# A change to a kernel

A Trainium2 kernel in raw Bass. Each change is traced through the code before it is run; then its result is given, and at the end why.

## The inputs

From the reference program:

~~~python
kernel_name = 'mk_lm_tower_d1_tok_ids512_r4_483175'
~~~

The reference program's inputs, by name, type and shape:

~~~text
x: int32 [2, 1024]
L0_tok_emb_table: float32 [125, 128]
L0_tok_conv_w: float32 [128, 4, 2]
L0_attn_Wq: float32 [512, 128]
L0_attn_Wk: float32 [512, 128]
L0_attn_Wv: float32 [512, 128]
L0_attn_Wo: float32 [128, 512]
L0_ffn_ln_g: float32 [128]
L0_ffn_ln_b: float32 [128]
L0_ffn_attn_w: float32 [128, 128]
L0_ffn_attn_b: float32 [128]
L0_ffn_gate_w: float32 [8, 128]
L0_ffn_fc1_w: float32 [8, 512, 128]
L0_ffn_fc1_b: float32 [8, 512]
L0_ffn_fc2_w: float32 [8, 128, 512]
L0_ffn_fc2_b: float32 [8, 128]
L0_ffn_next_w: float32 [128, 128]
L0_ffn_next_b: float32 [128]
~~~

## The kernel

This version passes the check below. Parts that the changes do not touch are left out, as marked.

~~~python
from contextlib import ExitStack
import concourse.bass as bass
from concourse import mybir
F32 = mybir.dt.float32
F32R = mybir.dt.float32r
I32 = mybir.dt.int32
ALU = mybir.AluOpType
ACT = mybir.ActivationFunctionType
AX = mybir.AxisListType
C = 128
B, S = 2, 1024
HEADS, D = 8, 64
PAIRS = HEADS // 2
STEPS = B * PAIRS
CHUNK = 128
NCH = B * S // CHUNK
KCH = S // CHUNK
GROUP = 4
NG = NCH // GROUP
E, HID = 8, 512
HC = HID // 128
DUOS = B * E // 2
TAPS = 2
EPS = 1e-5
SCALE = float(D) ** -0.5
BANK = 512
SLOTS = 3
UNITS = 2 * KCH
PARTS = KCH
TILES = KCH
CONV_BANK = (0, 1, 6, 7)
MAXES = [(v, qc, keys) for v in range(STEPS) for qc in range(KCH) for keys in range(2)]
AHEAD = 12
ROW_COUNT = 16 * 2 * GROUP
WARM_START = 7
IDS_BANK = (4, 5, 6, 7)
VOCAB_ROWS = 128
EARLY_EXPERTS, LATE_EXPERTS = range(4), range(4, E)
LATE_FEATURES = ("features",)
PROLOGUE = ([("k", 0), ("q", 0)] + [("max", *m) for m in MAXES[:6]] + [LATE_FEATURES]
            + [("max", *m) for m in MAXES[6:AHEAD]])
VALUES_BEHIND = {("q", 0): (0, 1), ("max", *MAXES[2]): (2, 3, 4, 5), ("max", *MAXES[5]): (6, 7),
                 ("max", *MAXES[7]): (8, 9, 10, 11), ("max", *MAXES[10]): (12, 13, 14, 15)}
EXP_TABLE_BEHIND = ("max", *MAXES[6])
FFN_ITEMS = {(STEPS - 1, 0): [("wo",)], (STEPS - 1, 3): [("nt",)], (STEPS - 1, 5): [("xa",)], (STEPS - 1, 6): [("last den", 0)]}
PREFILLED = (2, 4, 6)
UNFILLED = ((0, 2, 0), (STEPS - 1, 4, 0), (STEPS - 1, 4, 1))
def units_of(s, part):
    return [(s, 2 * (part % 4) + i, part // 4) for i in range(2)]
def beside_values(s, part):
    items = []
    if part == 0 and s + 1 < STEPS:
        items += [("k", s + 1), ("q", s + 1)]
    if part == 3 and s > 0:
        items.append(("den", s - 1))
    return items + FFN_ITEMS.get((s, part), [])
def part_items(s, part):
    maxes = [("max", *m) for m in MAXES[AHEAD + 2 * (s * PARTS + part):][:2]]
    items = maxes[:1]
    items += [("exp", *u) for u in units_of(s, part)] + maxes[1:]
    beside = beside_values(s, part)
    items += beside
    if part % 4 < 3:
        items.append(("fill", *units_of(s, part + 1)[0]))
    if s > 0 or part > 0:
        items += [("pv", *u) for u in units_of(*divmod(s * PARTS + part - 1, PARTS))]
    if part == 0 and s > 0:
        items.append(("o", s - 1, 1))
    if part == 4:
        items += [("o", s, 0)] * (s + 1 < STEPS) + [("inv", s - 1)] * (s > 0)
    if s == STEPS - 1 and part in (1, 2, 3):
        items.append(("norms", part))
    return items
def step_items(s):
    items = [item for part in range(PARTS) for item in part_items(s, part)]
    if s == STEPS - 1:
        items += [("join",)] + [("pv", *u) for u in units_of(s, PARTS - 1)] + [("hidden",), ("last den", 1)]
    return items
NO_SLOT = ("join", "hidden", "pv", "o", "inv", "norms", "fill")
def numbered(items, first):
    n = first
    for item in items:
        if item[0] in NO_SLOT:
            yield item, None
        else:
            yield item, n
            n += 1
STEP_ITEMS = [step_items(s) for s in range(STEPS)]
FIRST = [len(PROLOGUE)]
for items_of_step in STEP_ITEMS:
    FIRST.append(FIRST[-1] + len([i for i in items_of_step if i[0] not in NO_SLOT]))
ALL_ITEMS = PROLOGUE + [i for items_of_step in STEP_ITEMS for i in items_of_step if i[0] not in NO_SLOT]
FIRST_SLOT, LATE_SLOT, SUMS_SLOT = ((FIRST[-1] - 3 + i) % SLOTS for i in range(3))
def unit(s, kc, half):
    return s * UNITS + half * KCH + kc
WHOLE_SLOT = ("exp", "max", "k", "q")
FILLED = [item[1:] for n, item in enumerate(ALL_ITEMS)
          if item[0] == "exp" and item[2] in PREFILLED and item[1:] not in UNFILLED and ALL_ITEMS[n - SLOTS][0] in WHOLE_SLOT]
def filled_up_to(turn):
    return len([u for u in FILLED if 2 * u[0] + u[2] <= turn])
def tile_added(s, kc):
    return s // 2 * (KCH - 1) + (kc - 1 if kc > 1 else kc + 1)
def sums_made(s, half):
    return s // 2 * (KCH - 1) + (KCH - 3 if (s, half) == (STEPS - 1, 1) else KCH - 1)
def build(nc, x, tables, w_in, wo_in, small_in, next_b, fc_in, out):
    VOCAB = VOCAB_ROWS
    with ExitStack() as ctx:
        def sem(name):
            return ctx.enter_context(nc.semaphore(name))
        def sb(name, shape, dt=F32, scope=ctx):
            return scope.enter_context(nc.sbuf_tensor(name, shape, dt))
        slots = [ctx.enter_context(nc.psum_tensor(f"slot{i}", [128, 2 * BANK], F32)) for i in range(SLOTS)]
        acc_o = ctx.enter_context(nc.psum_tensor("acc_o", [128, 2 * BANK], F32))
        def bank(k):
            t = slots[k // 2] if k < 2 * SLOTS else acc_o
            return t[:, (k % 2) * BANK:(k % 2 + 1) * BANK]
        ident = sb("ident", [128, 128])
# ... lines 118 to 122 left out
        table_warmer = sb("table_warmer", [128, 2])
        woT = sb("woT", [128, PAIRS, C])
        small = sb("small", [128, 2 * C + 43])
        next_b_row = sb("next_b_row", [128, C])
# ... lines 127 to 139 left out
        with ExitStack() as att:
# ... lines 141 to 146 left out
            def operands(p, scope):
                return [sb(f"{name}{p}", [128, S], F32R, scope) for name in ("q_round", "q_rest", "k_round", "k_rest", "max_rows_of")]
# ... lines 149 to 154 left out
            with ExitStack() as early:
                xR = sb("xR", [C, B * S], F32R, early)
                xL = sb("xL", [C, B * S], F32R, early)
                q_round, q_rest, k_round, k_rest, max_rows_of = zip(operands(0, early), odd_operands)
                wR = sb("wR", [C, 2, PAIRS, 2 * D], F32R, early)
                wL = sb("wL", [C, 2, PAIRS, 2 * D], F32R, early)
            fc_late = sb("fc_late", [128, E - len(EARLY_EXPERTS), 2, HC, C], F32, att)
            xaT = sb("xaT", [C, B * S], F32, att)
# ... lines 163 to 174 left out
        PAD = 2 * NCH * C
        onehot = flat[:, PAD:PAD + B * (S + 1)].rearrange("p (b n) -> p b n", b=B)
        ids_rows = residual[0:NG, 0:GROUP, :].rearrange("p t c -> p (t c)")
        ids_whole, row_select = xL[0:NG, 0:BANK], xL[0:NG, BANK:BANK + NG]
        vflat = v_all[:, :, :, :].rearrange("p s k d -> p (s k d)")
# ... lines 180 to 182 left out
        def expert(e):
            return fc_early[:, e] if e in EARLY_EXPERTS else fc_late[:, e - LATE_EXPERTS[0]]
# ... lines 185 to 195 left out
        conv_filled, h0_made, residual_made = sem("conv_filled"), sem("h0_made"), sem("residual_made")
        xt_filled, x_rounded, x_rest = sem("xt_filled"), sem("x_rounded"), sem("x_rest")
        v_filled, v_sb = sem("v_filled"), sem("v_sb")
        x_stats, x_aggr, x_std, x_rstd, x_normed = (sem(n) for n in ("x_stats", "x_aggr", "x_std", "x_rstd", "x_normed"))
# ... lines 200 to 230 left out
        def release(item):
# ... lines 232 to 234 left out
            if kind in "qk":
                return split, 2 * item[1] + (1 if kind == "k" else 2)
            if kind == "max":
                return maxed, MAXES.index(item[1:]) + 1
            if kind == "features":
                return x_rest, NG
            if kind == "wo":
                return h1_made, 2
            if kind == "nt":
                return normT_made, 1
            if kind == "xa":
                return xa_made, 2
            return (inverted, STEPS + item[1]) if kind == "last den" else (den_copied, item[1] + 1)
        def head_rows(h):
            return slice(h * D, (h + 1) * D)
        last_pair = sums[STEPS % 2][0]
        duo_slots, late_slot = (slots[FIRST_SLOT], slots[SUMS_SLOT]), slots[LATE_SLOT]
        rows_dram = nc.dram_tensor("rows_scratch", [2, 2, BANK], F32, kind="Internal").ap()
        inv_dram = nc.dram_tensor("inv_scratch", [128, 2 * S // 128], F32, kind="Internal").ap()
# ... lines 254 to 256 left out
        def _(sp):
# ... lines 258 to 263 left out
            def spread(s):
                sp.wait_ge(den_copied, s + 1)
                sp.dma_start(den_flat[:, :], den_sb[0:128:32, :]).then_inc(den_spread, 16)
                sp.wait_ge(inverted, s + 1)
                sp.dma_start(inv_dram[:, :], inv_flat[:, :]).then_inc(inv_stored, 16)
                sp.wait_ge(inv_stored, s * 16 + 16)
                if s > 0:
                    sp.wait_ge(normalised, s)
                for h in range(2):
                    sp.dma_start(inv_sb[h * D:(h + 1) * D, :],
                                 inv_dram[h * 64:(h + 1) * 64, :].rearrange("(a p) n -> a (p n)", a=1)
                                 .partition_broadcast(D).rearrange("p a n -> p (a n)")).then_inc(inv_loaded, 16)
            def max_rows(v, half):
                i = 2 * v + half
                if i > 0:
                    sp.wait_ge(max_joined, GROUP + i)
                if i > 0:
                    sp.wait_ge(rows_loaded, ROW_COUNT * i)
                for c in range(GROUP):
                    qc = half * GROUP + c
                    if i == 0:
                        sp.wait_ge(max_joined, c + 1)
# ... lines 286 to 297 left out
            def load_experts(which, loaded):
                for e in which:
                    sp.dma_start(expert(e), fc_in[e]).then_inc(loaded, 16)
# ... lines 301 to 303 left out
            for s in range(STEPS):
                max_rows(s, 1)
                if s > 0:
                    spread(s - 1)
                if s + 1 < STEPS:
                    max_rows(s + 1, 0)
                if s == PAIRS:
                    sp.wait_ge(pv_done, unit(PAIRS, 0, 0))
                if s in (PAIRS, PAIRS + 1):
                    load_experts(early[s % PAIRS * 2:][:2], fc_loaded[0])
                elif s == STEPS - 2:
                    sp.wait_ge(split, 2 * STEPS)
                    load_experts(late[:2], fc_loaded[1])
            load_experts(late[2:], fc_loaded[1])
            for d in range(DUOS):
                if d < DUOS - 1:
                    sp.wait_ge(out_made, d + 1)
                else:
                    sp.wait_ge(last_out_made, 1)
                sp.dma_start(out_d[d // (DUOS // B), d % (DUOS // B)], out_sb[d % 2]).then_inc(out_stored[d % 2], 16)
            for stored in out_stored:
                sp.wait_ge(stored, 16 * DUOS // 2)
        @block.tensor
        def _(pe):
            def keep_warm(count, to):
                for _ in range(count):
                    pe.matmul(to[:, 0:128], ident[:, :], ident[:, :], start=True, stop=True)
            pe.wait_ge(consts_made, 1)
            keep_warm(WARM_START, bank(2))
            pe.wait_ge(ids_made, 1)
            for g in range(NG):
                pe.matmul(bank(IDS_BANK[g]), row_select[:, g:g + 1].broadcast_to([NG, 128]), ids_whole,
                          start=True, stop=True).then_inc(ids_spread, 1)
            pe.wait_ge(tables_loaded, 16)
            pe.matmul(bank(3)[:, 0:TAPS * C], embT, convT, start=True, stop=True).then_inc(folded_ready, 1)
            def conv(b):
                for g in range(b * NG // B, (b + 1) * NG // B):
                    pe.wait_ge(onehot_made, (g + 2) if b == 0 else NG + 1)
                    for j in range(GROUP):
                        c0 = (g * GROUP + j) * CHUNK - b * S
                        for t in range(TAPS):
                            last = pe.matmul(bank(CONV_BANK[g])[:, j * C:(j + 1) * C], onehot[:, b, c0 + t:c0 + t + CHUNK],
                                             folded[:, t * C:(t + 1) * C], start=(t == 0), stop=(t == TAPS - 1))
                    last.then_inc(conv_filled, 1)
            pe.wait_ge(folded_sb, 1)
            conv(0)
            conv(1)
            def x_to_features(g, to):
                for j in range(GROUP):
                    last = pe.transpose(to[:, j * CHUNK:(j + 1) * CHUNK], x1[:, g * GROUP + j, :], ident[:, :])
                return last
            def values(t):
                if t == 0:
                    pe.wait_ge(wv_rest, 1)
                    pe.wait_ge(h0_made, NG)
                elif t == KCH:
                    pe.wait_ge(x_rest, NG)
                if t >= 2:
                    pe.wait_ge(v_sb, t - 1)
                rows = slice(t * CHUNK, (t + 1) * CHUNK)
                for i, (xs, ws) in enumerate(((xR, wvR), (xL, wvR), (xR, wvL))):
                    last = pe.matmul(bank(6 + t % 2), xs[:, rows], ws[:, :], start=(i == 0), stop=(i == 2))
                last.then_inc(v_filled, 1)
            for g in range(NG // B):
                pe.wait_ge(x_normed, GROUP * (g + 1))
                x_to_features(g, bank(CONV_BANK[g])).then_inc(xt_filled, 1)
            def prep_item(item, slot):
                kind = item[0]
                if kind != "features":
                    v = item[1]
                    p = v % 2
                if kind in "qk":
                    w = "qk".index(kind)
                    for half in range(2):
                        if v == 0 and kind == "k":
                            pe.wait_ge(x_rest, half + 1)
                        cols = slice(v // PAIRS * S + half * BANK, v // PAIRS * S + (half + 1) * BANK)
                        for i, (ws, xs) in enumerate(((wR, xR), (wL, xR), (wR, xL))):
                            last = pe.matmul(slot[:, half * BANK:(half + 1) * BANK], ws[:, w, v % PAIRS, :], xs[:, cols],
                                             start=(i == 0), stop=(i == 2))
                elif kind == "features":
                    pe.wait_ge(x_late_normed, 1)
                    for g in range(NG // B, NG):
                        last = x_to_features(g, slot[:, g % (NG // B) * BANK:(g % (NG // B) + 1) * BANK])
                else:
                    _, _, qc, half = item
                    if qc == 0 and half == 0:
                        pe.wait_ge(rounded, 2 * v + 2)
                    for h in range(2):
                        last = pe.matmul(slot[:, h * BANK:(h + 1) * BANK],
                                         q_round[p][head_rows(h), qc * CHUNK:(qc + 1) * CHUNK],
                                         k_round[p][head_rows(h), half * BANK:(half + 1) * BANK], start=True, stop=True)
                last.then_inc(filled, 1)
            def wo_half(b, half, slot):
                for j in range(half * GROUP, (half + 1) * GROUP):
                    for r in range(PAIRS):
                        last = pe.matmul(slot[:, j * C:(j + 1) * C], attn_out[:, b * PAIRS + r, j * CHUNK:(j + 1) * CHUNK],
                                         woT[:, r, :], start=(r == 0), stop=(r == PAIRS - 1))
                return last
            def norm_transposed(b, slot):
                pe.wait_ge(n2_made, KCH * (b + 1))
                for j in range(KCH):
                    last = pe.transpose(slot[:, j * CHUNK:(j + 1) * CHUNK], normed2[:, j, :], ident[:, :])
                return last
            def xa_half(b, half, slot):
                cols = slice(half * BANK, (half + 1) * BANK)
                if half == 0:
                    pe.wait_ge(normT_made, b + 1)
                    pe.wait_ge(n1_made, KCH * (b + 1))
                pe.matmul(slot[:, cols], attn_wT, normT[:, cols], start=True, stop=False, skip_group_check=True)
                for j in range(half * GROUP, (half + 1) * GROUP):
                    last = pe.matmul(slot[:, j * CHUNK:(j + 1) * CHUNK], h1n[:, j, :], ident[:, :],
                                     start=False, stop=True, skip_group_check=True)
                return last
            def ffn_item(item, slot):
                kind = item[0]
                if kind == "wo":
                    pe.wait_ge(normalised, PAIRS)
                    pe.wait_ge(wo_loaded, 16)
                    wo_half(0, 0, slot)
                    last = wo_half(0, 1, slot)
                elif kind == "nt":
                    last = norm_transposed(0, slot)
                else:
                    pe.wait_ge(small_loaded, 32)
                    xa_half(0, 0, slot)
                    last = xa_half(0, 1, slot)
                last.then_inc(filled, 1)
            def scores(item, slot):
                _, s, kc, half = item
                p, keys, cols = s % 2, slice(kc * CHUNK, (kc + 1) * CHUNK), slice(half * BANK, (half + 1) * BANK)
                if kc == 0 and half == 0:
                    pe.wait_ge(split, 2 * s + 2)
                terms = [(k_round[p], q_round[p]), (k_round[p], q_rest[p]), (k_rest[p], q_round[p])]
                ahead = item[1:] in FILLED
                if not ahead:
                    terms.append((minus_rows, max_rows_of[p]))
                for i, (ks, qs) in enumerate(terms):
                    if i == 3 and kc == 0:
                        pe.wait_ge(rows_loaded, ROW_COUNT * (2 * s + half + 1))
                    for h in range(2):
                        stationary = ks[head_rows(h), :] if i == 3 else ks[head_rows(h), keys]
                        last = pe.matmul(slot[:, h * BANK:(h + 1) * BANK], stationary, qs[head_rows(h), cols],
                                         start=(i == 0 and not ahead), stop=(i == len(terms) - 1), skip_group_check=ahead)
                last.then_inc(filled, 1)
            def weigh_values(item):
                _, s, kc, half = item
                cols = slice(half * BANK, (half + 1) * BANK)
                pe.wait_ge(exped, unit(s, kc, half) + 1)
                if kc == 0 and s > 0:
                    pe.wait_ge(o_copied, 2 * s - 1 + half)
                for h in range(2):
                    last = pe.matmul(acc_o[head_rows(h), cols], v_all[:, s, kc, head_rows(h)],
                                     probs[unit(s, kc, half) % TILES][:, h, :], start=(kc == 0), stop=(kc == KCH - 1))
                last.then_inc(pv_done, 1)
            def denominators(s, slot):
                for half in range(2):
                    pe.wait_ge(summed[s % 2][half], sums_made(s, half))
                for half in range(2):
                    for h in range(2):
                        quad = 32 * (2 * h + half)
                        last = pe.matmul(slot[quad:quad + 32, 0:BANK], ones[:, 0:32], sums[s % 2][half][:, h, :], start=True, stop=True)
                last.then_inc(filled, 1)
            def last_denominators(half, slot):
                s = STEPS - 1
                parts = [sums[s % 2][half]]
                pe.wait_ge(summed[s % 2][half], sums_made(s, half))
                if half == 1:
                    pe.wait_ge(joined, 1)
                    parts.append(last_pair)
                for h in range(2):
                    for i, part in enumerate(parts):
                        last = pe.matmul(slot[head_rows(h), 0:BANK], ones[:, :], part[:, h, :],
                                         start=(i == 0), stop=(i == len(parts) - 1))
                last.then_inc(filled, 1)
            def hidden(d):
                if d == 0:
# ... lines 481 to 483 left out
                    pe.wait_ge(xa_made, 2)
                elif d == 1:
                    pe.wait_ge(inverted, STEPS + 1)
                elif d in (DUOS // B, DUOS // B + DUOS // B // 2):
                    pe.wait_ge(xa_made, 2 + 1 + (d > DUOS // B))
                if d >= 2:
                    pe.wait_ge(hid_made, 2 * HC * (d - 1))
                slot = duo_slots[d % 2][:, :].rearrange("p (e r n) -> p e r n", e=2, r=HC)
                for i in range(2):
                    b, e = d // (DUOS // B), d % (DUOS // B) * 2 + i
                    toks = slice(b * S + e * CHUNK, b * S + (e + 1) * CHUNK)
                    for r in range(HC):
                        last = pe.matmul(slot[:, i, r], expert(e)[:, 0, r, :], xaT[:, toks], start=True, stop=True)
                last.then_inc(hid_filled, 1)
            def second(d):
                pe.wait_ge(hid_made, 2 * HC * (d + 1))
                if d >= 2:
                    pe.wait_ge(z_biased, d - 1)
                for i in range(2):
                    e = d % (DUOS // B) * 2 + i
                    o = (d % 2) * BANK + i * CHUNK
                    for r in range(HC):
                        last = pe.matmul(acc_o[:, o:o + CHUNK], expert(e)[:, 1, r, :], hidT[d % 2][:, i, r, :],
                                         start=(r == 0), stop=(r == HC - 1))
                last.then_inc(y_filled, 1)
            def third(d):
                pe.wait_ge(y_made, d + 1)
                for i in range(2):
                    o = (d % 2) * BANK + 2 * CHUNK + i * C
                    last = pe.matmul(acc_o[:, o:o + C], yT[d % 2][:, i * CHUNK:(i + 1) * CHUNK], next_wT,
                                     start=True, stop=True)
                last.then_inc(z_filled, 1)
            for n, item in enumerate(PROLOGUE):
                if n < 2:
                    pe.wait_ge(w_rest, n + 1)
# ... lines 519 to 524 left out
            for s in range(STEPS):
                for item, n in numbered(STEP_ITEMS[s], FIRST[s]):
                    if item[0] == "pv":
                        weigh_values(item)
                    elif item[0] == "hidden":
                        hidden(0)
                    if n is None:
                        continue
                    slot = slots[n % SLOTS]
                    if item[0] == "exp" and item[1:] in FILLED:
                        pe.wait_ge(filled_in, FILLED.index(item[1:]) + 1)
                    else:
                        pe.wait_ge(*release(ALL_ITEMS[n - SLOTS]))
                    if item[0] == "exp":
                        scores(item, slot)
                    elif item[0] == "den":
                        denominators(item[1], slot)
                    elif item[0] == "last den":
                        last_denominators(item[1], slot)
                    elif item[0] in ("wo", "nt", "xa"):
                        ffn_item(item, slot)
                    else:
                        prep_item(item, slot)
            def late_wo(half):
                pe.wait_ge(last_normalised, half + 1)
                wo_half(1, half, late_slot).then_inc(wo_filled, 1)
# ... lines 551 to 571 left out
            third(DUOS - 1)
        @block.scalar
        def _(act):
            act.dma_start(tables_sb[:, :], tables).then_inc(tables_loaded, 16)
            for w in (1, 0, 2):
                act.dma_start(raw_w[:, w], w_in[:, w]).then_inc(w_loaded, 16)
            act.wait_ge(consts_made, 1)
            act.activation(table_warmer[:, 0:1], eps[:, 0:1], ACT.Sqrt)
            def relu(g):
                act.wait_ge(conv_filled, g + 1)
                act.activation(h0[:, g * GROUP:(g + 1) * GROUP, :],
                               bank(CONV_BANK[g]).rearrange("p (t c) -> p t c", c=C), ACT.Relu).then_inc(h0_made, 1)
            def x_round(g, source):
                act.copy(xR[:, g * BANK:(g + 1) * BANK], source).then_inc(x_rounded, 1)
            def x_sqrt(g):
                own = slice(g * GROUP % KCH, g * GROUP % KCH + GROUP)
                act.wait_ge(x_aggr, GROUP * (g + 1))
                act.activation(std[:, 0, own], mv[:, own, 1], ACT.Sqrt, bias=eps[:, 0:1]).then_inc(x_std, 1)
            act.wait_ge(w_loaded, 48)
            act.copy(wR[:, 1, :, :], raw_w[:, 1]).then_inc(weights_sb, 1)
            relu(0)
            act.copy(wR[:, 0, :, :], raw_w[:, 0]).then_inc(weights_sb, 1)
            relu(1)
            x_sqrt(0)
            x_sqrt(1)
            act.copy(wvR[:, :], raw_w[:, 2].rearrange("c r n -> c (r n)")).then_inc(weights_sb, 1)
            relu(2)
            relu(3)
            for g in range(NG // B):
                act.wait_ge(xt_filled, g + 1)
                x_round(g, bank(CONV_BANK[g]))
            def act_item(item, n):
                kind, slot = item[0], slots[n % SLOTS]
                if kind == "exp":
                    _, s, kc, half = item
                    u = unit(s, kc, half)
                    act.wait_ge(filled, n + 1)
                    if u >= TILES:
                        act.wait_ge(pv_done, u - TILES + 1)
                        before = (u - TILES) // UNITS
                        act.wait_ge(summed[before % 2][1 - half], tile_added(before, kc))
                    act.activation(probs[u % TILES][:, :, :].rearrange("p h n -> p (h n)"), slot[:, :],
                                   ACT.Exp, scale=SCALE).then_inc(exped, 1)
                elif kind == "features":
                    act.wait_ge(filled, n + 1)
                    for g in range(NG // B, NG):
                        x_round(g, slot[:, g % (NG // B) * BANK:(g % (NG // B) + 1) * BANK])
                elif kind in "qk":
                    act.wait_ge(filled, n + 1)
                    act.copy((q_round if kind == "q" else k_round)[item[1] % 2][:, :], slot[:, :]).then_inc(rounded, 1)
                elif kind == "den":
                    act.wait_ge(filled, n + 1)
                    if item[1] > 0:
                        act.wait_ge(den_spread, 16 * item[1])
                    act.copy(den_sb[:, :], slot[:, 0:BANK]).then_inc(den_copied, 1)
                elif kind == "nt":
                    act.wait_ge(filled, n + 1)
                    norm_t(0, slot)
                elif kind == "xa":
                    act.wait_ge(filled, n + 1)
                    for half in range(2):
                        xa_copy(0, half, slot)
            def ln_sqrt(b):
                act.wait_ge(ln_aggr, KCH * (b + 1))
                act.activation(std[:, 0, :], mv[:, :, 1], ACT.Sqrt, bias=eps[:, 0:1]).then_inc(ln_std, 1)
                act.activation(std[:, 1, :], mv[:, :, 1], ACT.Sqrt, scale=1.0 + EPS,
                               bias=eps_squared[:, 0:1]).then_inc(ln_std, 1)
            def early_norms(which, dst, done):
                for j in range(KCH):
                    act.activation(dst[:, j, :], residual[:, j, :], ACT.Identity, bias=shift[:, which, j:j + 1],
                                   scale=rstd[:, which, j:j + 1]).then_inc(done, 1)
            def norm_t(b, slot):
                if b == 0:
                    act.wait_ge(small_loaded, 32)
                act.activation(normT[:, :], slot[:, :], ACT.Identity, bias=b_col, scale=g_col).then_inc(normT_made, 1)
            def xa_copy(b, half, slot):
                act.activation(xaT[:, b * S + half * BANK:b * S + (half + 1) * BANK], slot[:, half * BANK:(half + 1) * BANK],
                               ACT.Identity, bias=attn_b_col).then_inc(xa_made, 1)
            def value_copy(t):
                b, kc = divmod(t, KCH)
                act.wait_ge(v_filled, t + 1)
                act.copy(v_all[:, b * PAIRS:(b + 1) * PAIRS, kc, :],
                         bank(6 + t % 2).rearrange("p (r d) -> p r d", r=PAIRS)).then_inc(v_sb, 1)
            def fill(unit_item):
                _, s, kc, half = unit_item
                n = ALL_ITEMS.index(("exp", s, kc, half))
                act.wait_ge(*release(ALL_ITEMS[n - SLOTS]))
                act.wait_ge(plane_loaded, 16 * (2 * s + half) + 16)
                act.activation(slots[n % SLOTS][:, :], max_planes[half][:, :], ACT.Copy, scale=-1.0).then_inc(filled_in, 1)
            def o_copy(s, half):
                cols = slice(half * BANK, (half + 1) * BANK)
                if s == 0 and half == 0:
                    act.wait_ge(residual_made, NG)
                act.wait_ge(pv_done, unit(s, KCH - 1, half) + 1)
                act.copy(attn_out[:, s, cols], acc_o[:, cols]).then_inc(o_copied, 1)
            for n, item in enumerate(PROLOGUE):
                act_item(item, n)
                if n == 1:
                    for g in range(NG // B, NG):
                        x_sqrt(g)
                elif item == EXP_TABLE_BEHIND:
                    act.activation(table_warmer[:, 1:2], eps[:, 0:1], ACT.Exp)
                for t in VALUES_BEHIND.get(item, ()):
                    value_copy(t)
            for s in range(STEPS):
                for item, n in numbered(STEP_ITEMS[s], FIRST[s]):
                    if item[0] == "fill" and item[1:] in FILLED:
                        fill(item)
                    elif item[0] == "o":
                        o_copy(item[1], item[2])
                    elif item == ("norms", 1):
                        ln_sqrt(0)
                    elif item == ("norms", 2):
                        act.wait_ge(shifted, 2)
                        early_norms(1, normed2, n2_made)
                    elif item == ("norms", 3):
                        early_norms(0, h1n, n1_made)
                    if n is not None:
                        act_item(item, n)
            def gelu_hidden(d):
                act.wait_ge(hid_filled, d + 1)
                if d >= 2:
                    act.wait_ge(y_filled, d - 1)
                slot = duo_slots[d % 2][:, :].rearrange("p (e r n) -> p e r n", e=2, r=HC)
                for i in range(2):
                    e = d % (DUOS // B) * 2 + i
                    for r in range(HC):
                        act.activation(hidT[d % 2][:, i, r, :], slot[:, i, r], ACT.Gelu,
                                       bias=fc1_b_col[:, e * HC + r:e * HC + r + 1]).then_inc(hid_made, 1)
            def gelu_z(d):
                act.wait_ge(z_biased, d + 1)
                if d >= 2:
                    act.wait_ge(out_made, d - 1)
                act.activation(z_act[d % 2], z_pre[d % 2], ACT.Gelu).then_inc(z_made, 1)
            def late_norm_t():
                act.wait_ge(nt_filled, 1)
                norm_t(1, late_slot)
            def late_xa():
                for half in range(2):
                    act.wait_ge(xa_filled, half + 1)
                    xa_copy(1, half, late_slot)
            act.wait_ge(summed[(STEPS - 1) % 2][1], tile_added(STEPS - 1, 1))
            gelu_hidden(0)
            gelu_hidden(1)
            gelu_z(0)
            ln_sqrt(1)
            gelu_hidden(2)
            late_norm_t()
            gelu_z(1)
            gelu_hidden(3)
            late_xa()
            for d in range(DUOS // B, DUOS):
                gelu_hidden(d)
                gelu_z(d - 2)
            gelu_z(DUOS - 2)
            gelu_z(DUOS - 1)
        @block.vector
        def _(dve):
            dve.wait_ge(consts_made, 1)
            dve.tensor_copy(iota_f[:, :], iota_i[:, :]).then_inc(iota_cast, 1)
            dve.memset(onehot[:, :, 0:1], 0.0).then_inc(onehot_made, 1)
            dve.wait_ge(iota_cast, 1)
            dve.tensor_copy(row_select, ident[0:NG, 0:NG])
            dve.wait_ge(ids_loaded, 16)
            dve.tensor_scalar(ids_whole, ids_rows.bitcast(I32), float(VOCAB - 1), 0.0, ALU.min, ALU.add).then_inc(ids_made, 1)
            def make_onehot(g):
                b, first = g // (NG // B), g % (NG // B) * BANK
                dve.wait_ge(ids_spread, g + 1)
                dve.tensor_scalar(onehot[:, b, 1 + first:1 + first + BANK], bank(IDS_BANK[g]), iota_f[:, 0:1], None,
                                  ALU.is_equal).then_inc(onehot_made, 1)
            make_onehot(0)
            make_onehot(1)
            dve.wait_ge(folded_ready, 1)
            dve.tensor_copy(folded[:, :], bank(3)[:, 0:TAPS * C]).then_inc(folded_sb, 1)
            make_onehot(2)
            make_onehot(3)
            def x_statistics(g):
                if g == NG // B:
                    dve.wait_ge(x_normed, KCH)
                dve.wait_ge(h0_made, g + 1)
                chunks = range(g * GROUP, (g + 1) * GROUP)
                for t in chunks:
                    dve.bn_stats(stats[:, t % KCH, :], h0[:, t, :]).then_inc(x_stats, 1)
                for t in chunks:
                    dve.wait_ge(x_stats, t + 1)
                    dve.bn_aggr(mv[:, t % KCH, :], stats[:, t % KCH, :]).then_inc(x_aggr, 1)
            def x_inverse(g):
                own = slice(g * GROUP % KCH, g * GROUP % KCH + GROUP)
                dve.wait_ge(x_std, g + 1)
                dve.reciprocal(rstd[:, 0, own], std[:, 0, own]).then_inc(x_rstd, 1)
            def x_normalise(g):
                dve.wait_ge(x_rstd, g + 1)
                for t in range(g * GROUP, (g + 1) * GROUP):
                    dve.tensor_scalar(x1[:, t, :], h0[:, t, :], mv[:, t, 0:1], rstd[:, 0, t:t + 1],
                                      ALU.subtract, ALU.mult).then_inc(x_normed, 1)
            def x_rests(g, source):
                dve.wait_ge(x_rounded, g + 1)
                dve.tensor_tensor(xL[:, g * BANK:(g + 1) * BANK], source,
                                  xR[:, g * BANK:(g + 1) * BANK].bitcast(F32), ALU.subtract).then_inc(x_rest, 1)
            def weight_rests(w):
                dve.wait_ge(weights_sb, 2 - w)
                dve.tensor_tensor(wL[:, w, :, :], raw_w[:, w],
                                  wR[:, w, :, :].bitcast(F32), ALU.subtract).then_inc(w_rest, 1)
            def dve_item(item, n):
                kind, slot = item[0], slots[n % SLOTS]
                if kind == "features":
                    for g in range(NG // B, NG):
                        x_rests(g, slot[:, g % (NG // B) * BANK:(g % (NG // B) + 1) * BANK])
                elif kind in "qk":
                    v = item[1]
                    whole, rest = (q_round, q_rest) if kind == "q" else (k_round, k_rest)
                    dve.wait_ge(rounded, 2 * v + (1 if kind == "k" else 2))
                    dve.tensor_tensor(rest[v % 2][:, :], slot[:, :], whole[v % 2][:, :].bitcast(F32),
                                      ALU.subtract).then_inc(split, 1)
                elif kind == "max":
                    _, v, qc, keys = item
                    dve.wait_ge(filled, n + 1)
                    dve.reduce_max(half_maxes[:, :, qc, keys], slot[:, :].rearrange("p (h n) -> p h n", h=2),
                                   AX.X).then_inc(maxed, 1)
                    own, turn = slice(qc - GROUP + 1, qc + 1), 2 * v + qc // GROUP
                    if turn == 0:
                        own = slice(qc, qc + 1)
                    if keys == 1 and (turn == 0 or qc % GROUP == GROUP - 1):
                        dve.wait_ge(maxed, MAXES.index(item[1:]) + 1)
                        if turn > 1:
                            dve.wait_ge(rows_loaded, ROW_COUNT * (turn - 1))
                        dve.reduce_max(maxes[:, :, own], half_maxes[:, :, own, :], AX.X).then_inc(max_joined, 1)
                elif kind == "wo":
                    dve.wait_ge(filled, n + 1)
                    for half in range(2):
                        add_and_stats(0, half, slot)
                elif kind == "last den":
                    half = item[1]
                    cols = slice(half * BANK, (half + 1) * BANK)
                    dve.wait_ge(filled, n + 1)
                    dve.reciprocal(attn_out[:, STEPS - 1, cols], slot[:, 0:BANK]).then_inc(inverted, 1)
                    dve.wait_ge(inverted, STEPS + half)
                    dve.wait_ge(pv_done, unit(STEPS - 1, KCH - 1, half) + 1)
                    dve.tensor_tensor(attn_out[:, STEPS - 1, cols], acc_o[:, cols], attn_out[:, STEPS - 1, cols],
                                      ALU.mult).then_inc(last_normalised, 1)
            def join_last_pair():
                dve.wait_ge(den_copied, STEPS - 1)
                dve.wait_ge(exped, unit(STEPS - 1, KCH - 1, 1) + 1)
                dve.tensor_tensor(last_pair[:, :, :], probs[KCH - 2][:, :, :], probs[KCH - 1][:, :, :], ALU.add).then_inc(joined, 1)
            def invert(s):
                dve.wait_ge(den_spread, s * 16 + 16)
                dve.reciprocal(inv_flat[:, :], den_flat[:, :]).then_inc(inverted, 1)
            def add_and_stats(b, half, slot):
                own = range(half * GROUP, (half + 1) * GROUP)
                chunks = slice(b * KCH + half * GROUP, b * KCH + (half + 1) * GROUP)
                if b == 0 and half == 0:
                    dve.wait_ge(residual_made, NG)
                if b == 1 and half == 0:
                    dve.wait_ge(n1_made, KCH)
                dve.tensor_tensor(residual[:, chunks, :], slot[:, half * BANK:(half + 1) * BANK]
# ... lines 827 to 833 left out
            def ln_inverse(b):
                dve.wait_ge(ln_std, 2 * (b + 1))
                dve.reciprocal(rstd[:, :, :], std[:, :, :]).then_inc(ln_rstd, 1)
                dve.wait_ge(ln_rstd, b + 1)
            def ln_shift():
                for which in range(2):
                    dve.scalar_tensor_tensor(shift[:, which, :], mv[:, :, 0], -1.0, rstd[:, which, :],
                                             ALU.mult, ALU.mult).then_inc(shifted, 1)
            def late_norms(which, dst, done):
                for j in range(KCH):
                    dve.tensor_scalar(dst[:, j, :], residual[:, KCH + j, :], mv[:, j, 0:1], rstd[:, which, j:j + 1],
                                      ALU.subtract, ALU.mult).then_inc(done, 1)
            def dve_step(s):
                for item, n in numbered(STEP_ITEMS[s], FIRST[s]):
                    if item[0] == "inv":
                        invert(item[1])
                    elif item[0] == "join":
                        join_last_pair()
                    elif item == ("norms", 1):
                        ln_inverse(0)
                        ln_shift()
                    elif n is not None:
                        dve_item(item, n)
            weight_rests(1)
            x_statistics(0)
            weight_rests(0)
            x_statistics(1)
            for g in range(NG // B):
                x_inverse(g)
                x_normalise(g)
            dve.wait_ge(weights_sb, 3)
            dve.tensor_tensor(wvL[:, :], raw_w[:, 2].rearrange("c r n -> c (r n)"), wvR[:, :].bitcast(F32), ALU.subtract).then_inc(wv_rest, 1)
            for g in range(NG // B):
                x_rests(g, bank(CONV_BANK[g]))
            for g in range(NG // B, NG):
                x_statistics(g)
            for n, item in enumerate(PROLOGUE):
                dve_item(item, n)
                if n == 1:
                    for g in range(NG // B, NG):
                        x_inverse(g)
            for s in range(STEPS):
                dve_step(s)
            def y_bias(d):
                e = d % (DUOS // B) * 2
                if d == 0:
                    dve.wait_ge(small_loaded, 32)
                dve.wait_ge(y_filled, d + 1)
                dve.tensor_tensor(yT[d % 2].rearrange("c (e n) -> c e n", e=2),
                                  acc_o[:, (d % 2) * BANK:(d % 2) * BANK + 2 * CHUNK].rearrange("c (e n) -> c e n", e=2),
                                  fc2_b_col[:, e:e + 2].unsqueeze(2).broadcast_to([C, 2, CHUNK]), ALU.add).then_inc(y_made, 1)
            def z_bias(d):
                dve.wait_ge(z_filled, d + 1)
                if d >= 2:
                    dve.wait_ge(z_made, d - 1)
                dve.tensor_tensor(z_pre[d % 2],
                                  acc_o[:, (d % 2) * BANK + 2 * CHUNK:(d % 2 + 1) * BANK].rearrange("p (e c) -> p e c", e=2),
                                  next_b_row[:, :].unsqueeze(1).broadcast_to([128, 2, C]), ALU.add).then_inc(z_biased, 1)
            def late_add_and_stats(half):
                dve.wait_ge(wo_filled, half + 1)
                add_and_stats(1, half, late_slot)
            late_add_and_stats(0)
            y_bias(0)
            z_bias(0)
# ... lines 898 to 916 left out
        def _(pool):
# ... lines 918 to 932 left out
            last.then_inc(pads_made, 1)
            late = slice(KCH, 2 * KCH)
            pool.wait_ge(x_aggr, 2 * KCH)
            pool.tensor_tensor(x1[:, late, :], h0[:, late, :], mv[:, :, 0:1].broadcast_to([128, KCH, C]),
# ... lines 937 to 944 left out
            for g in range(NG):
                own = slice(g * GROUP, (g + 1) * GROUP)
                pool.tensor_tensor(residual[:, own, :], h0[:, own, :], x1[:, own, :], ALU.add).then_inc(residual_made, 1)
            def add(s, kc, half):
                even = sums[s % 2][half]
                chain = odd_sum if kc % 2 else even
                own = summed[s % 2][half]
                pool.wait_ge(exped, unit(s, kc, half) + 1)
                if kc == 2 and s > 1:
                    pool.wait_ge(den_copied, s - 1)
                elif kc == 3 and s + half > 0:
                    before = (s, 0) if half else (s - 1, 1)
                    pool.wait_ge(summed[before[0] % 2][before[1]], sums_made(*before))
                elif kc > 3:
                    pool.wait_ge(own, tile_added(s, kc - 2))
                first = probs[kc - 2] if kc < 4 else chain
                pool.tensor_tensor(chain[:, :, :], first[:, :, :], probs[kc][:, :, :], ALU.add).then_inc(own, 1)
            def join_chains(s, half):
                even, own = sums[s % 2][half], summed[s % 2][half]
                pool.wait_ge(own, sums_made(s, half) - 1)
                pool.tensor_tensor(even[:, :, :], even[:, :, :], odd_sum[:, :, :], ALU.add).then_inc(own, 1)
            def normalise(s):
                pool.wait_ge(inv_loaded, s * 32 + 32)
                pool.tensor_tensor(attn_out[:, s, :], attn_out[:, s, :], inv_sb[:, :], ALU.mult).then_inc(normalised, 1)
            for s in range(STEPS):
                for half in range(2):
                    last_half = (s, half) == (STEPS - 1, 1)
                    for kc in range(2, KCH - 2 if last_half else KCH):
                        if half == 1 and s > 0 and kc == (4 if last_half else 6):
                            normalise(s - 1)
                        add(s, kc, half)
# ... lines 976 to 982 left out
_OUT = ((2, 1024, 128), "float32")
def laid_out(inputs):
# ... lines 985 to 991 left out
    for o in range(C):
        for t in range(TAPS):
            tables[o // 4 * 4:o // 4 * 4 + 4, VOCAB_ROWS + t * C + o] = conv_w[o, :, t]
    w_in = np.stack([vectors[n].T.reshape(C, PAIRS, 128) for n in ("attn_Wq", "attn_Wk", "attn_Wv")], axis=1)
    wo_in = vectors["attn_Wo"].reshape(C, PAIRS, 128).transpose(2, 1, 0)
    bias_rows = np.concatenate([vectors["ffn_fc1_b"].reshape(E * HC, 128), vectors["ffn_fc2_b"],
                                np.stack([vectors[n] for n in ("ffn_ln_g", "ffn_ln_b", "ffn_attn_b")])])
# ... lines 999 to 1005 left out
def kernel(**inputs):
# ... lines 1007 to 1011 left out
    for name, a in laid_out(inputs).items():
        arrays[f"in_{name}"] = a
        args.append(nc.dram_tensor(f"in_{name}", a.shape, mybir.dt.from_np(a.dtype), kind="ExternalInput").ap())
    args.append(nc.dram_tensor("out_h", _OUT[0], mybir.dt.from_np(np.dtype(_OUT[1])), kind="ExternalOutput").ap())
# ... lines 1016 to 1019 left out
~~~

## The check

Each version is built for the chip and then run in the instruction-level simulator with its race detector on. The run must end, and the outputs must be finite and agree with the reference within bounds. A version can fail by a data race, a semaphore race, a deadlock, NaN or inf, wrong values, a read of memory that it has not written, or a refusal by the build. The simulator fills memory that was never written with NaN and refuses most reads of bytes that still belong to an earlier tile.

## Change 1, to the kernel above

~~~diff
--- before.py
+++ after.py
@@ -32,7 +32,7 @@
 MAXES = [(v, qc, keys) for v in range(STEPS) for qc in range(KCH) for keys in range(2)]
 AHEAD = 12
 ROW_COUNT = 16 * 2 * GROUP
-WARM_START = 7
+WARM_START, WARM_TABLES, WARM_CONV = 4, 2, 4
 IDS_BANK = (4, 5, 6, 7)
 VOCAB_ROWS = 128
 EARLY_EXPERTS, LATE_EXPERTS = range(4), range(4, E)
@@ -334,6 +334,7 @@
             for g in range(NG):
                 pe.matmul(bank(IDS_BANK[g]), row_select[:, g:g + 1].broadcast_to([NG, 128]), ids_whole,
                           start=True, stop=True).then_inc(ids_spread, 1)
+            keep_warm(WARM_TABLES, bank(2))
             pe.wait_ge(tables_loaded, 16)
             pe.matmul(bank(3)[:, 0:TAPS * C], embT, convT, start=True, stop=True).then_inc(folded_ready, 1)
             def conv(b):
@@ -345,6 +346,7 @@
                             last = pe.matmul(bank(CONV_BANK[g])[:, j * C:(j + 1) * C], onehot[:, b, c0 + t:c0 + t + CHUNK],
                                              folded[:, t * C:(t + 1) * C], start=(t == 0), stop=(t == TAPS - 1))
                     last.then_inc(conv_filled, 1)
+            keep_warm(WARM_CONV, bank(2))
             pe.wait_ge(folded_sb, 1)
             conv(0)
             conv(1)
@@ -356,8 +358,8 @@
                 if t == 0:
                     pe.wait_ge(wv_rest, 1)
                     pe.wait_ge(h0_made, NG)
-                elif t == KCH:
-                    pe.wait_ge(x_rest, NG)
+                elif t >= KCH and t % GROUP == 0:
+                    pe.wait_ge(x_rest, t // GROUP + 1)
                 if t >= 2:
                     pe.wait_ge(v_sb, t - 1)
                 rows = slice(t * CHUNK, (t + 1) * CHUNK)
@@ -374,13 +376,16 @@
                     p = v % 2
                 if kind in "qk":
                     w = "qk".index(kind)
-                    for half in range(2):
-                        if v == 0 and kind == "k":
-                            pe.wait_ge(x_rest, half + 1)
-                        cols = slice(v // PAIRS * S + half * BANK, v // PAIRS * S + (half + 1) * BANK)
-                        for i, (ws, xs) in enumerate(((wR, xR), (wL, xR), (wR, xL))):
-                            last = pe.matmul(slot[:, half * BANK:(half + 1) * BANK], ws[:, w, v % PAIRS, :], xs[:, cols],
-                                             start=(i == 0), stop=(i == 2))
+                    cols = [slice(v // PAIRS * S + half * BANK, v // PAIRS * S + (half + 1) * BANK) for half in range(2)]
+                    terms = ((wR, xR), (wL, xR), (wR, xL))
+                    first = v == 0 and kind == "k"
+                    order = [(half, i) for half in range(2) for i in range(3)]
+                    for half, i in sorted(order, key=lambda at: at[1] == 2) if first else order:
+                        if first and i != 1:
+                            pe.wait_ge(x_rounded if i == 0 else x_rest, half + 1)
+                        ws, xs = terms[i]
+                        last = pe.matmul(slot[:, half * BANK:(half + 1) * BANK], ws[:, w, v % PAIRS, :], xs[:, cols[half]],
+                                         start=(i == 0), stop=(i == 2))
                 elif kind == "features":
                     pe.wait_ge(x_late_normed, 1)
                     for g in range(NG // B, NG):
@@ -740,9 +745,9 @@
                 dve.tensor_scalar(onehot[:, b, 1 + first:1 + first + BANK], bank(IDS_BANK[g]), iota_f[:, 0:1], None,
                                   ALU.is_equal).then_inc(onehot_made, 1)
             make_onehot(0)
-            make_onehot(1)
             dve.wait_ge(folded_ready, 1)
             dve.tensor_copy(folded[:, :], bank(3)[:, 0:TAPS * C]).then_inc(folded_sb, 1)
+            make_onehot(1)
             make_onehot(2)
             make_onehot(3)
             def x_statistics(g):
~~~

### Trace

1. The hunks, in order.
 - Constants: `WARM_START` goes 7 to 4; `WARM_TABLES` = 2 and `WARM_CONV` = 4 are new.
 - PE: `keep_warm(WARM_TABLES, bank(2))` is added between the ids matmuls and the `tables_loaded` wait. It touches slots[1], first bank.
 - PE: `keep_warm(WARM_CONV, bank(2))` is added before the `folded_sb` wait, same bank.
 - `values(t)`: the wait on `x_rest` NG at t=8 becomes x_rest 3 at t=8 and 4 at t=12.
 - `prep_item` for "k"/"q": the six matmuls are reordered for ("k", 0), and their waits become `x_rounded` for i=0 and `x_rest` for i=2. Touches xR, xL, wR, wL and the slot of item 0.
 - DVE: `make_onehot(1)` moves behind the `folded` copy. Touches bank 5, onehot, bank 3 and folded; semaphores onehot_made and folded_sb.

2. Warm matmuls. `bank(2)` is `slots[1][:, 0:512]`. The ids matmuls use banks 4 to 7, the folding matmul bank 3, the convolutions banks 0, 1, 6, 7. Does any engine read bank 2 while a warm matmul writes it? The first item in slots[1] is n=1, ("q", 0), issued later on PE. DVE's copy out of `bank(3)[:, 0:TAPS * C]` may run beside the four WARM_CONV matmuls, but banks 2 and 3 are different banks, and the Trainium skill's PSUM page puts the collision at one bank and quadrant. The operands are `ident`, guarded by `consts_made`, with a 128-column output. These additions are clean.

3. Moved `make_onehot(1)`. New DVE order: memset (onehot_made 1), onehot 0 (2), `wait_ge(folded_ready, 1)`, folded copy, onehot 1 (3), onehot 2 (4), onehot 3 (5). Can this form a cycle? PE raises folded_ready after ids_made and tables_loaded, neither of which needs onehot 1. PE `conv(0)` g=0 waits for 2 and reads at most columns 385 to 512 (j=3, t=1), written by the memset and onehot 0. g=1 waits for 3 and starts at column 512. `conv(1)` waits for 5, so the reads of banks 6 and 7 by onehots 2 and 3 are over before it writes them. No cycle, and each column has its writer before its reader.

4. Side effect of that move: `relu(0)` can now write h0 while onehot 1 is being written. Could h0 lie over that part of onehot? PE's conv g=1 already reads those same columns with nothing ordering it against `relu(0)`, so an overlap would have broken the passing version as well. onehot 1 reads bank 5, which conv never writes. This one closes on the disjointness just shown.

5. `values(t)`. t=8 to 11 read columns 1024 to 1535 of xR and xL, which are group 2; `x_rests(2, ...)` raises x_rest to 3. t=12 to 15 read group 3, and 4 is waited for at t=12. All x_rest increments come from DVE: 1 and 2 from the bank loop, 3 and 4 from "features". ACT's `x_round` for each group precedes the corresponding x_rest through `wait_ge(x_rounded, g + 1)`. The xR data are therefore covered too. The outputs go to banks 6 and 7, guarded by `v_sb` as before.

6. `prep_item` for ("k", 0), data side. `sorted` by `at[1] == 2` is stable and gives (0,0), (0,1), (1,0), (1,1), (0,2), (1,2). Waits: x_rounded 1 at (0,0), none at (0,1), x_rounded 2 at (1,0), none at (1,1), x_rest 1 at (0,2), x_rest 2 at (1,2). Terms 0 and 1 read xR only, written by ACT's `x_round(g)`. Term 2 reads xL, written by DVE. Weights: wR[:, 1] and wL[:, 1] stand behind `w_rest` 1. Every SBUF operand is ready. Two accumulation groups are open together, one in each bank, so the `start=True` of (1,0) does not clear bits of half 0.

7. `prep_item` for ("k", 0), output side. Which banks does it write, and who else is using them? Item n=0; ACT's and DVE's handlers take `slots[n % SLOTS]`, which is slots[0]: half 0 is bank 0, half 1 is bank 1. `CONV_BANK = (0, 1, 6, 7)`, and just before PE ran `x_to_features(g, bank(CONV_BANK[g])).then_inc(xt_filled, 1)` for g=0, 1, so the transposed x stands in banks 0 and 1. It has two readers: ACT `x_round(g, bank(CONV_BANK[g]))`, giving x_rounded g+1, and DVE `x_rests(g, bank(CONV_BANK[g]))`, which subtracts `xR` from `source`, giving x_rest g+1.

8. Which wait protects the second reader? In the old code (0,0) stood behind `pe.wait_ge(x_rest, 1)`, so both readers of bank 0 had finished, and (1,0) behind x_rest 2. Now (0,0) stands behind x_rounded 1 only. DVE's `x_rests(0)` itself begins with `dve.wait_ge(x_rounded, 1)`. The same increment therefore releases PE's write to bank 0 and DVE's read of bank 0, and nothing orders the two. The x_rest wait now comes at (0,2), after four matmuls have written over both banks. Bank 1 behaves the same with x_rounded 2.

9. Could another wait supply the order? The loop has `pe.wait_ge(w_rest, n + 1)`, which for n=0 is w_rest 1, raised by `weight_rests(1)`, DVE's first work after the onehots and ahead of `x_rests(0)`. `values(0)` waits for wv_rest, but VALUES_BEHIND puts it with ("q", 0), after item 0; wv_rest also precedes x_rests on DVE. The rest of the prologue loop body (the six lines after the `w_rest` wait) is left out. The old in-item waits x_rest 1 and 2 were the printed guard, and no printed line before (0,0) waits for x_rest.

10. Consequence. PE writes bank 0, all 128 partitions, while DVE reads the same bytes: a read against an unordered write, and by the Trainium skill's PSUM page also a bank collision when simultaneous. If PE gets there first, DVE subtracts xR from a partial key product and xL is wrong, spoiling values and scores. That is a later symptom of the same missing order. The non-first "q" and "k" items keep the old order and need no new wait: x_rest 2 was met in item 0 for batch 0.

11. Weighing. Warm matmuls, onehot order and values waits hold. The fault is the write of ("k", 0) into banks 0 and 1 with DVE's `x_rests(0)` and `x_rests(1)` unordered against it. It exists on every schedule, so a race detector should report it before any numerical comparison. No wait was made unreachable, so a hang is not expected. The remaining doubt is the unseen part of the prologue loop. Forecast: a data race in PSUM.

Verdict before the run: it fails with a data race (chance of passing: 5 in 100).

### Result

The version failed with a data race.

~~~text
PsumBankConflict: PSUM bank conflict (core 0): PE WRITE(slot0) and the earlier DVE READ(slot0) both use PSUM bank 0, partitions 0-31, and nothing orders them: the earlier instruction is DVE instruction #39 and engine PE is only synchronized with DVE instructions through #37.
Prior Instruction I-3866 : DVE TensorTensor wait:S[x_rounded]>=1 out=[dt.float32r@xL_set:[[2048, 128], [1, 512]]] in=[dt.float32@slot0_set:[[1024, 128], [1, 512]], dt.float32@xR_set:[[2048, 128], [1, 512]]] op=AluOpType.subtract  update:S[x_rest]++1
Current Instruction I-464 :  PE Matmult wait:S[x_rounded]>=1 out=[dt.float32@slot0_set:[[1024, 128], [1, 512]]] in=[dt.float32r@xR_set:[[2048, 128], [1, 512]], dt.float32r@wR_set+512:[[1024, 128], [1, 128]]] start_tensor_calc=True stop_tensor_calc=False tile_size=(128, 128) tile_position=(0, 0) 
~~~

## Trying a fix

Steps 7 and 8 found this fault: PE's `x_rounded` >= 1 matmul into bank 0 of slot0 is term (0,0) of ("k", 0), and DVE instruction #39 is `x_rests(0)`, reading that bank. PE is ordered only through DVE #37. Giving the transposes banks 2 and 3 keeps the early start.

~~~diff
--- before.py
+++ after.py
@@ -35,4 +35,5 @@
 WARM_START, WARM_TABLES, WARM_CONV = 4, 2, 4
 IDS_BANK = (4, 5, 6, 7)
+XT_BANK = (2, 3)
 VOCAB_ROWS = 128
 EARLY_EXPERTS, LATE_EXPERTS = range(4), range(4, E)
@@ -369,5 +370,5 @@
             for g in range(NG // B):
                 pe.wait_ge(x_normed, GROUP * (g + 1))
-                x_to_features(g, bank(CONV_BANK[g])).then_inc(xt_filled, 1)
+                x_to_features(g, bank(XT_BANK[g])).then_inc(xt_filled, 1)
             def prep_item(item, slot):
                 kind = item[0]
@@ -605,5 +606,5 @@
             for g in range(NG // B):
                 act.wait_ge(xt_filled, g + 1)
-                x_round(g, bank(CONV_BANK[g]))
+                x_round(g, bank(XT_BANK[g]))
             def act_item(item, n):
                 kind, slot = item[0], slots[n % SLOTS]
@@ -870,5 +871,5 @@
             dve.tensor_tensor(wvL[:, :], raw_w[:, 2].rearrange("c r n -> c (r n)"), wvR[:, :].bitcast(F32), ALU.subtract).then_inc(wv_rest, 1)
             for g in range(NG // B):
-                x_rests(g, bank(CONV_BANK[g]))
+                x_rests(g, bank(XT_BANK[g]))
             for g in range(NG // B, NG):
                 x_statistics(g)
~~~

Item 0 now writes banks 0 and 1, whose `relu` reads are finished once `x_normed` reaches 8. Bank 3's `folded` copy is behind `folded_sb`, and bank 2 held only warm output. Item 1 reuses banks 2 and 3 after PE has met `x_rest` 2 in item 0, so both readers are done. No count or space changes. The remaining risk is a left-out prologue line or a hidden second fault; a pass is likely. Chance of passing: 91 in 100.

The patched version passed the check.

The run confirms that with `XT_BANK = (2, 3)` nothing unordered is left in banks 0 and 1; the patched version was not run on a chip. The patch cures the fault and adds no wait. The early start of `("k", 0)` on `x_rounded` stays, and no printed overlap is given up. Putting the x_rest waits back before (0,0) and (1,0) would also order the reads, but would undo that start. The other hunks were not tested alone.

## Why change 1 failed

The deciding rule is in the Trainium skill's PSUM page: two engines on one bank and quadrant need ordering, whatever bytes they touch. Before the change, `pe.wait_ge(x_rest, half + 1)` ahead of the first matmul in each bank supplied it. That page says the hardware does not arbitrate: it raises an error, and colliding reads mostly return wrong data. So if the two accesses overlap in time on a chip, that error and most likely wrong data are to be expected (not run).

The trace in hindsight. The forecast was right. Steps 7 and 8 decided it, and they hold. The message names the pair for bank 0; the same fault in bank 1 follows from the code but is not named. Step 4 infers from the passing version, and not from the left-out allocations, that h0 does not lie over those columns; the patched version keeps the moved `make_onehot(1)` and passed. Step 9 left open six unprinted prologue lines; the failing result settles that they hold no wait that orders the read. The patched version passed with those lines untouched.

To carry over. When a wait is moved later or swapped for an earlier semaphore because an operand is ready sooner, check also what that wait protected at the destination: list every earlier access by another engine to the PSUM bank and quadrants being overwritten, and find what orders each before the write.
